# A change to a kernel

A Trainium2 kernel in raw Bass. Each change is traced through the code before it is run; then its result is given, and at the end why.

## The inputs

From the reference program:

~~~python
kernel_name = 'mk_decoder_postln_d2_seqx_r4_c6d460'
~~~

The reference program's inputs, by name, type and shape:

~~~text
x: float32 [4, 512, 512]
ctx_1024: float32 [4, 512, 256]
L0_attn_q_w: float32 [512, 512]
L0_attn_q_b: float32 [512]
L0_attn_k_w: float32 [512, 512]
L0_attn_k_b: float32 [512]
L0_attn_v_w: float32 [512, 512]
L0_attn_v_b: float32 [512]
L0_attn_o_w: float32 [512, 512]
L0_attn_o_b: float32 [512]
L0_xattn_in_proj_w: float32 [512, 256]
L0_xattn_conv_w: float32 [512, 1, 4]
L0_xattn_conv_b: float32 [512]
L0_xattn_x_proj_w: float32 [48, 512]
L0_xattn_dt_proj_w: float32 [512, 16]
L0_xattn_dt_proj_b: float32 [512]
L0_xattn_A_log: float32 [512, 16]
L0_xattn_D: float32 [512]
L0_ffn_w_fc: float32 [1280, 512]
L0_ffn_w_proj: float32 [512, 1280]
L1_attn_weight_qkv: float32 [768, 512]
L1_attn_weight_proj: float32 [512, 512]
L1_xattn_Wq: float32 [512, 2048]
L1_xattn_Wk: float32 [256, 2048]
L1_xattn_Wv: float32 [256, 2048]
L1_xattn_Wo: float32 [2048, 512]
L1_xattn_gq: float32 [128]
L1_xattn_gk: float32 [128]
L1_ffn_lut: float32 [16]
L1_ffn_gate_idx: int32 [1376, 512]
L1_ffn_up_idx: int32 [1376, 512]
L1_ffn_down_idx: int32 [512, 1376]
~~~

## The kernel

This version passes the check below. Parts that the changes do not touch are left out, as marked.

~~~python
from contextlib import ExitStack
import numpy as np
import concourse.bass as bass
from concourse import mybir
F32 = mybir.dt.float32
I32 = mybir.dt.int32
U32 = mybir.dt.uint32
ALU = mybir.AluOpType
ACT = mybir.ActivationFunctionType
AX = mybir.AxisListType
P = 128
B, S, D = 4, 512, 512
KD = D // P
NT = S // P
CTX = 256
KC = CTX // P
H0 = 16
HD = D // H0
DI, NST, DTR, KW = 512, 16, 16, 4
KI = DI // P
# ... lines 21 to 36 left out
START = 1
STORED0 = 16
def after(c, per, k):
    return c * per + k
# ... lines 41 to 52 left out
def build(nc, io, stages=5):
# ... lines 54 to 57 left out
    with ExitStack() as ctx:
# ... lines 59 to 62 left out
        bank = [ctx.enter_context(nc.psum_tensor(f"bank{i}", [P, 512], F32)) for i in range(8)]
        sb = Space(nc, 16512)
        ident = sb("ident", [P, P])
        ones = sb("ones", [P, P])
# ... lines 67 to 69 left out
        xc = sb("xc", [P, 2, NT, D])
        xT = sb("xT", [P, KD, S])
        xo = sb("xo", [P, NT, D])
# ... lines 73 to 82 left out
        ln_sum = sem("ln_sum")
# ... lines 84 to 89 left out
        a_full = sem("a_full")
        a_done = sem("a_done")
        v_full = sem("v_full")
# ... lines 93 to 98 left out
        list4(*[("x", k) for k in range(KD)], *[("k", 0, t) for t in range(NT)], *[("v", 0, t) for t in range(NT)],
              ("q", 0), ("kT", 0))
        for hh in range(XH):
# ... lines 102 to 106 left out
                list4(*[("v", hh // 4 + 1, t) for t in range(NT)])
            if hh + 1 < XH:
                list4(("kT", hh + 1))
            list4(*[("pT", hh, k) for k in range(NT)])
            if hh % 4 == 2 and hh // 4 < 3:
# ... lines 112 to 117 stand in the diff
        L0 = [16 * n for n in (16, 2, 2, 5, 2)]
        def x_count(n, i):
            return 16 * (n * B // 2 + i + 1)
        def hold(eng):
            eng.sem_inc(passed, 1)
        def ln_first(dve, T, k, free, psum, x, scalar=None):
            dve.wait_ge(ln_out, START + free)
            if scalar is None:
                dve.tensor_tensor(rsum[:, k, :], psum, x, ALU.add).then_inc(ln_sum, 1)
            else:
                dve.scalar_tensor_tensor(rsum[:, k, :], psum, scalar, x, ALU.mult, ALU.add)\
                    .then_inc(ln_sum, 1)
            dve.wait_ge(ln_sum, START + T + 1)
            dve.bn_stats(st6[:, k, 0:6], rsum[:, k, :]).then_inc(ln_stats, 1)
            dve.wait_ge(ln_stats, START + T + 1)
            hold(dve)
            dve.bn_aggr(mv[:, k, :], st6[:, k, 0:6]).then_inc(ln_moments, 1)
        def ln_pool(pool, T, k):
            pool.wait_ge(ln_moments, START + T + 1)
            hold(pool)
            pool.tensor_scalar(rstd[:, k, 1:2], mv[:, k, 1:2], LN_EPS, None, ALU.add).then_inc(ln_eps, 1)
            pool.wait_ge(ln_eps, START + T + 1)
            pool.tensor_tensor(rstd[:, k, 0:1], rstd[:, k, 1:2], mhalf[:, 0:1], ALU.pow).then_inc(ln_rstd, 1)
        def ln_last(dve, T, k, dst):
            dve.wait_ge(ln_rstd, START + T + 1)
            dve.tensor_scalar(dst, rsum[:, k, :], mv[:, k, 0:1], rstd[:, k, 0:1],
                              ALU.subtract, ALU.mult).then_inc(ln_out, 1)
        s1 = Space(nc, shared_end)
        wq = s1("wq", [P, KD, D]); wk = s1("wk", [P, KD, D])
        wv = s1("wv", [P, KD, D]); wo = s1("wo", [P, KD, D])
        w_in = s1("w_in", [P, KC, DI])
        w_xp = s1("w_xp", [P, KI, DTR + 2 * NST])
        w_dt = s1("w_dt", [DTR, DI])
        qb = s1("qb", [P, KD]); qbn = s1("qbn", [P, KD])
        rows = s1("rows", [1, 3, D])
        cw = s1("cw", [P, KI, KW]); cb = s1("cb", [P, KI])
        dtb = s1("dtb", [P, KI]); Dc = s1("Dc", [P, KI])
        A = s1("A", [P, KI, NST])
        ctxT = s1("ctxT", [P, KC, S])
        xpad = s1("xpad", [P, KI, S + KW - 1])
# ... lines 158 to 164 stand in the diff
        va = s1("va", [P, NT, 4, P + 2])
        kvb = s1("kvb", [P, 4, P]); ksb = s1("ksb", [P, 4, H0])
        zr = s1("zr", [H0, S])
        er = s1("er", [P, 2, 2, S])
        attnT = xT
        e_t = yacc
        x1 = xo
# ... lines 172 to 174 left out
        xdbl_full = sem("xdbl_full"); xdbl_copied = sem("xdbl_copied"); xdbl_stored = sem("xdbl_stored")
        b_loaded = [sem("b_loaded0"), sem("b_loaded1")]
        sp_e = sem("sp_e"); sp_l = sem("sp_l"); sp_d = sem("sp_d"); sp_s = sem("sp_s")
        sp_a = sem("sp_a"); dt_ready = sem("dt_ready"); du_ready = sem("du_ready")
        neg_ready = sem("neg_ready"); qk_ready = sem("qk_ready"); v_ready = sem("v_ready")
        kv_ready = sem("kv_ready")
        z_full = sem("z_full"); z_eps = sem("z_eps"); z_ready = sem("z_ready")
        rz_ready = sem("rz_ready"); attn_ready = sem("attn_ready")
        dA_ready = sem("dA_ready"); dBu_ready = sem("dBu_ready")
        scanned = sem("scanned"); hC_ready = sem("hC_ready"); y_part = sem("y_part"); y_added = sem("y_added")
        silu_ready = sem("silu_ready"); y_sum = sem("y_sum"); y_gated = sem("y_gated")
        NU = (NST // 2) * KI
        NA1, NV1 = 28, 16
        s2 = Space(nc, shared_end)
        w1 = s2("w1", [P, KD, F0]); w2 = s2("w2", [P, KF0, D])
        am = s2("am", [P, 2, 4])
        hT = s2("hT", [P, KF0, S]); hr = s2("hr", [P, 2, S])
# ... lines 192 to 257 left out
        def _(sp):
# ... lines 259 to 279 left out
            for n, name in enumerate(("k_b", "v_b", "o_b")):
                sp.dma_start(rows[:, n, :], io[name].rearrange("(a d) -> a d", a=1)).then_inc(stage_loaded[0], 16)
            sp.dma_start(cw[:], io["conv_w"].rearrange("(k p) n -> p k n", p=P)).then_inc(stage_loaded[0], 16)
            sp.dma_start(A[:], io["A_log"].rearrange("(k p) n -> p k n", p=P)).then_inc(stage_loaded[0], 16)
            with sp.Fori(0, B // 2) as i:
                for p in range(2):
                    c = 2 * i + p
                    sp.wait_ge(ln_sum, START + after(c, 8, 0))
# ... lines 288 to 291 left out
                    sp.wait_ge(xdbl_copied, START + c + 1)
                    sp.dma_start(bc_dram[bass.ds(c, 1), :, :, :].rearrange("a e n s -> (a e n) s"),
                                 xdbl[DTR:DTR + 2 * NST, :]).then_inc(xdbl_stored, 16)
                    sp.wait_ge(xdbl_stored, START + 16 * (c + 1))
                    hold(sp)
                    for q in range(NST // 2):
                        sp.wait_ge(hC_ready, START + after(c, NU, max(0, (q - 1) * KI)))
# ... lines 299 to 342 left out
        @block.tensor
        def _(pe):
            def group(dst, pairs, inc=None):
                for k, (l, r) in enumerate(pairs):
                    m = pe.matmul(dst, l, r, start=(k == 0), stop=(k == len(pairs) - 1))
# ... lines 348 to 355 stand in the diff
                pe.wait_ge(loaded, START + count)
                for k in range(KD):
                    d = a_bank(n, c, k0 + k)
                    for t in range(NT):
                        m = pe.transpose(d[:, t * P:(t + 1) * P], src[:, t, k * P:(k + 1) * P], ident[:, :])
                    m.then_inc(a_full, 1)
# ... lines 362 to 365 left out
            with pe.Fori(0, B // 2) as i:
                for p in range(2):
                    c = 2 * i + p
                    pe.wait_ge(ctx_loaded, START + 16 * (c + 1))
                    for et in range(KI):
                        d = a_bank(0, c, et)
# ... lines 372 to 418 stand in the diff
                group(bank[6][:, 0:2], [(ones[:, :], am[:, 0, 0:2])], abs_all)
                pe.wait_ge(tern, START + 2)
                with pe.Fori(0, B // 2) as i:
                    for p in range(2):
                        c = 2 * i + p
                        turn(1, c, 0, xc[:, p], x_loaded[p], x_count(1, i))
                        a_ready(1, c, 3)
                        for f in range(KF0):
                            d = a_bank(1, c, 4 + f)
                            group(d[:, :], [(w1[:, k, f * P:(f + 1) * P], xT[:, k, :]) for k in range(KD)], a_full)
                        pe.wait_ge(h_ready, START + after(c, KF0, KF0))
                        pe.wait_ge(ln_sum, START + T0[1] + after(c, 4, 0))
                        for t in range(NT):
                            group(bank[4 + t][:, :], [(hT[:, f, t * P:(t + 1) * P], w2[:, f, :]) for f in range(KF0)], v_full)
            if stages >= 3:
                pe.wait_ge(stage_loaded[2], START + L0[2])
                with pe.Fori(0, B // 2) as i:
                    for p in range(2):
                        c = 2 * i + p
                        turn(2, c, 0, xc[:, p], x_loaded[p], x_count(2, i))
                        a_ready(2, c, 3)
                        for b in range(B):
                            for n in range(2):
                                d = a_bank(2, c, 4 + 2 * b + n)
                                group(d[:, 0:QKV // 2], [(xT[:, k, b * P:(b + 1) * P], wqkv[:, k, n * QKV // 2:(n + 1) * QKV // 2])
                                                         for k in range(KD)], a_full)
                        pe.wait_ge(ln_sum, START + T0[2] + after(c, 4, 0))
                        for b in range(B):
# ... lines 447 to 451 left out
                            m.then_inc(a_full, 1)
                            a_ready(2, c, 12 + b)
                            group(bank[4 + b][:, :], [(at3T[:, k, b * P:(b + 1) * P], wpr[:, k, :]) for k in range(KD)], v_full)
            if stages >= 4:
                pe.wait_ge(stage_loaded[3], START + L0[3])
                with pe.Fori(0, B // 2) as i:
                    for p in range(2):
                        c = 2 * i + p
                        def bank4(*name):
                            k = TILES4[name]
                            pe.wait_ge(a_done, START + A0[3] + after(c, PER_A[3], max(0, k - 2)))
# ... lines 463 to 476 left out
                        def turn_keys(hh):
# ... lines 478 to 481 left out
                            m.then_inc(a_full, 1)
# ... lines 483 to 493 left out
                        def turn_weights(hh):
                            pe.wait_ge(p_ready, START + after(c, 4 * XH, 4 * hh + 4))
                            for k in range(NT):
# ... lines 497 to 499 left out
                                m.then_inc(a_full, 1)
# ... lines 501 to 506 left out
                        for k in range(KD):
# ... lines 508 to 510 left out
                            m.then_inc(a_full, 1)
# ... lines 512 to 534 left out
                        pe.wait_ge(ln_sum, START + T0[3] + after(c, 4, 0))
                        for hh in range(XH):
                            pe.wait_ge(wo_loaded[hh % 2], START + 16 * after(c, XH // 2, hh // 2 + 1))
                            for t in range(NT):
                                m = pe.matmul(bank[4 + t][:, :], oT[:, hh, t * P:(t + 1) * P], woh[:, hh % 2, :],
                                              start=(hh == 0), stop=(hh == XH - 1))
                                if hh == XH - 1:
                                    m.then_inc(v_full, 1)
                                elif t == NT - 1:
                                    m.then_inc(wo_used, 1)
            if stages >= 5:
                pe.wait_ge(stage_loaded[4], START + L0[4])
                with pe.Fori(0, B // 2) as i:
                    for p in range(2):
                        c = 2 * i + p
                        turn(4, c, 0, xc[:, p], x_loaded[p], x_count(4, i))
                        a_ready(4, c, 3)
                        for f, f0, fw in tiles(F1):
                            d = a_bank(4, c, 4 + f)
                            group(d[0:fw, :], [(wg[:, k, f0:f0 + fw], xT[:, k, :]) for k in range(KD)], a_full)
                            pe.wait_ge(h5_ready, START + after(c, KF1, max(0, f - 1)))
                            pe.wait_ge(ln_sum, START + T0[4] + after(c, 4, 0))
                            group(bank[6 + f % 2][0:fw, :], [(wu[:, k, f0:f0 + fw], xT[:, k, :]) for k in range(KD)], v_full)
                        pe.wait_ge(h5_ready, START + after(c, KF1, KF1))
                        pe.wait_ge(down_loaded, START + 32)
                        for t in range(NT):
                            pe.wait_ge(ln_sum, START + T0[4] + after(c, 4, max(0, t - 1)))
                            group(bank[4 + t % 2][:, :], [(h5[0:fw, f, t * P:(t + 1) * P], wdn[0:fw, f, :])
                                                          for f, _, fw in tiles(F1)], v_full)
        @block.scalar
# ... lines 565 to 571 stand in the diff
            act.activation(A[:, :, :], A[:, :, :], ACT.Exp).then_inc(A_exp, 1)
            act.wait_ge(pads_set, START + 3)
            act.wait_ge(A_neg, START + 2)
            with act.Fori(0, B // 2) as i:
                for p in range(2):
# ... lines 577 to 581 left out
                    act.wait_ge(ln_sum, START + after(c, 8, 0))
                    for k in range(KD):
                        d = filled(0, c, 4 + k)
                        bring(xT[:, k, :], d[:, :])
                    def exp_relu(j, k, bias, minus):
                        d = filled(0, c, k)
                        act.wait_ge(qk_ready, START + after(c, 8, max(0, j - 1)))
                        act.activation(er[:, j % 2, 0, :], d[:, :], ACT.Relu, scale=-1.0, bias=minus).then_inc(neg_ready, 1)
                        act.activation(er[:, j % 2, 1, :], d[:, :], ACT.Relu, bias=bias)
                        act.wait_ge(neg_ready, START + after(c, 8, j + 1))
                        act.activation(er[:, j % 2, 0, :], er[:, j % 2, 0, :], ACT.Exp, scale=-1.0).then_inc(a_done, 1)
                    for et in range(KI):
                        act.wait_ge(conv_done, START + after(c, KI, et + 1))
                        act.activation(u[:, et, :], h[:, et // 2, et % 2, :], ACT.Silu, bias=cb[:, et:et + 1]).then_inc(u_ready, 1)
                    act.wait_ge(xdbl_full, START + c + 1)
                    act.wait_ge(xdbl_stored, START + 16 * c)
                    act.activation(xdbl[:, :], bank[6][0:DTR + 2 * NST, :], ACT.Copy).then_inc(xdbl_copied, 1)
                    for et in range(KI):
                        d = filled(0, c, 8 + et)
                        act.activation(dt[:, et, :], d[:, :], ACT.Relu, bias=dtb[:, et:et + 1])
                        act.activation(e_t[:, et, :], d[:, :], ACT.Abs, bias=dtb[:, et:et + 1]).then_inc(a_done, 1)
                    for et in range(KI):
                        act.wait_ge(a_done, START + A0[0] + after(c, PER_A[0], 8 + et + 1))
                        act.activation(e_t[:, et, :], e_t[:, et, :], ACT.Exp, scale=-1.0).then_inc(sp_e, 1)
                    for et in range(KI):
                        act.wait_ge(sp_e, START + after(c, KI, et + 1))
                        act.activation(du[:, et, :], e_t[:, et, :], ACT.Ln, bias=1.0).then_inc(sp_l, 1)
                    for q in range(NST // 2):
                        for et in range(KI):
                            U = q * KI + et
                            if q == 0:
                                act.wait_ge(dt_ready, START + after(c, KI, et + 1))
                            act.wait_ge(scanned, START + after(c, NU, max(0, U - 1)))
# ... lines 615 to 618 left out
                            if U < 8:
                                if U < KD:
                                    exp_relu(U, 12 + U, qb[:, U:U + 1], qbn[:, U:U + 1])
                                else:
                                    exp_relu(U, 12 + U, 0.0, 0.0)
# ... lines 624 to 630 stand in the diff
                                    bring(er[:, g // 2, g % 2, :], d[:, :])
                    for et in range(KI):
                        act.wait_ge(ln_out, START + after(c, 8, 4))
                        act.activation(xT[:, et, :], x1[:, et, :], ACT.Silu).then_inc(silu_ready, 1)
            if stages >= 2:
                act.wait_ge(ln_sum, START + after(B, 8, -4))
# ... lines 637 to 639 left out
                with act.Fori(0, B // 2) as i:
                    for p in range(2):
                        c = 2 * i + p
                        for k in range(KD):
                            d = filled(1, c, k)
                            bring(xT[:, k, :], d[:, :])
                        for f in range(KF0):
                            d = filled(1, c, 4 + f)
                            act.wait_ge(h_ready, START + after(c, KF0, max(0, f - 1)))
                            act.activation(hr[:, f % 2, :], d[:, :], ACT.Relu, scale=am[:, 1, 0:1]).then_inc(a_done, 1)
            if stages >= 3:
                act.wait_ge(stage_loaded[2], START + L0[2])
                with act.Fori(0, B // 2) as i:
                    for p in range(2):
                        c = 2 * i + p
                        for k in range(KD):
                            d = filled(2, c, k)
                            bring(xT[:, k, :], d[:, :])
# ... lines 658 to 670 left out
                        act.wait_ge(ln_sum, START + T0[2] + after(c, 4, 0))
# ... lines 672 to 683 left out
            if stages >= 4:
                act.wait_ge(stage_loaded[3], START + L0[3])
                act.wait_ge(g2_ready, START + 1)
                with act.Fori(0, B // 2) as i:
                    for p in range(2):
                        c = 2 * i + p
                        def got(*name):
                            k = TILES4[name]
                            act.wait_ge(a_full, START + A0[3] + after(c, PER_A[3], k + 1))
# ... lines 693 to 732 left out
            if stages >= 5:
                act.wait_ge(a_done, START + A0[4])
# ... lines 735 to 743 left out
                with act.Fori(0, B // 2) as i:
                    for p in range(2):
# ... lines 746 to 749 left out
                        for f, f0, fw in tiles(F1):
                            d = filled(4, c, 4 + f)
                            act.wait_ge(h5_ready, START + after(c, KF1, max(0, f - 1)))
                            act.activation(sg[0:fw, f % 2, :], d[0:fw, :], ACT.Silu).then_inc(a_done, 1)
        @block.vector
        def _(dve):
            def norms(n, c, psum_of, x_of, dst_of, k0, v0, scalar=None, between=()):
                def first(t):
                    dve.wait_ge(v_full, START + V0[n] + after(c, PER_V[n], v0 + t + 1))
                    ln_first(dve, T0[n] + after(c, PER_T[n], k0 + t), t % 2, T0[n] + after(c, PER_T[n], max(0, k0 + t - 1)), psum_of(t), x_of(t), scalar)
                def last(t):
                    ln_last(dve, T0[n] + after(c, PER_T[n], k0 + t), t % 2, dst_of(t))
                first(0)
                for step in between:
                    step()
                for t in range(1, NT):
                    first(t)
                    last(t - 1)
                last(NT - 1)
            dve.memset(mhalf[:, :], -0.5)
            dve.memset(ones[:, :], 1.0).then_inc(ones_set, 1)
            dve.memset(xpad[:, :, 0:KW - 1], 0.0).then_inc(pads_set, 1)
            dve.memset(dA[:, :, :, 0:1], 0.0).then_inc(pads_set, 1)
            dve.memset(va[:, :, :, P:P + 2], 1.0).then_inc(pads_set, 1)
            dve.wait_ge(A_exp, START + 1)
            dve.tensor_scalar(A[:, :, :], A[:, :, :], -1.0, None, ALU.mult).then_inc(A_neg, 1)
            dve.tensor_scalar(qbn[:, :], qb[:, :], -1.0, None, ALU.mult).then_inc(A_neg, 1)
            dve.wait_ge(consts_in, START + 48)
            with dve.Fori(0, B // 2) as i:
                for p in range(2):
                    c = 2 * i + p
                    for et in range(KI):
                        cv = h[:, et // 2, et % 2, :]
                        dve.wait_ge(a_done, START + A0[0] + after(c, PER_A[0], et + 1))
                        dve.wait_ge(y_part, START + after(c, NU, 0))
                        dve.tensor_scalar(cv, xpad[:, et, KW - 1:KW - 1 + S], cw[:, et, KW - 1:KW], None, ALU.mult)\
                            .then_inc(conv_step, 1)
                        for j in range(KW - 2, -1, -1):
                            dve.wait_ge(conv_step, START + after(c, 3 * KI, 3 * et + KW - 1 - j))
                            dve.scalar_tensor_tensor(cv, xpad[:, et, j:j + S], cw[:, et, j:j + 1], cv, ALU.mult, ALU.add)\
# ... lines 790 to 800 stand in the diff
                        dve.wait_ge(dBu_ready, START + after(c, NU, U + 1))
                        hf = h[:, s, :, :].rearrange("p n s -> p (n s)")
                        dve.tensor_tensor_scan(hf, dA[:, s, :, :].rearrange("p n s -> p (n s)"), hf, 0.0,
                                               ALU.mult, ALU.add).then_inc(scanned, 1)
                        if et == 0:
# ... lines 806 to 818 stand in the diff
                            j = U - 1
# ... lines 820 to 859 stand in the diff
                    dve.tensor_reduce(am[:, 0, n:n + 1], w[:, :, :].rearrange("p k n -> p (k n)"), AX.X, ALU.add,
                                      apply_absolute_value=True).then_inc(abs_sum, 1)
                dve.wait_ge(abs_all, START + 1)
                dve.tensor_scalar(am[:, 1, 0:2], bank[6][:, 0:2], 1.0 / (D * F0), 1e-5, ALU.mult, ALU.max).then_inc(thr_set, 1)
                dve.wait_ge(thr_set, START + 1)
                dve.tensor_scalar(am[:, 1, 2:4], am[:, 1, 0:2], 0.7, None, ALU.mult).then_inc(thr_set, 1)
                dve.wait_ge(thr_set, START + 2)
                dve.tensor_scalar(am[:, 0, 2:4], am[:, 1, 2:4], -1.0, None, ALU.mult).then_inc(thr_set, 1)
# ... lines 868 to 876 left out
                with dve.Fori(0, B // 2) as i:
                    for p in range(2):
                        c = 2 * i + p
                        for f in range(KF0):
                            dve.wait_ge(a_done, START + A0[1] + after(c, PER_A[1], 4 + f + 1))
                            dve.tensor_tensor(hT[:, f, :], hr[:, f % 2, :], hr[:, f % 2, :], ALU.mult).then_inc(h_ready, 1)
                        dve.wait_ge(stored, STORED0 + 16 * B + 16 * c)
                        norms(1, c, lambda t: bank[4 + t][:, :], lambda t: xc[:, p, t, :], lambda t: xo[:, t, :], 0, 0,
                              scalar=am[:, 1, 1:2])
            if stages >= 3:
                dve.wait_ge(stage_loaded[2], START + L0[2])
                with dve.Fori(0, B // 2) as i:
                    for p in range(2):
                        c = 2 * i + p
                        def scores(b):
                            s = sc[:, b * H0:(b + 1) * H0, 0:b + 1]
                            dve.wait_ge(sm_sub, START + after(c, B, 0))
                            for a in range(b + 1):
                                n = pairs_to(b) + a
                                dve.wait_ge(pr_ready, START + after(c, PAIRS, n + 1))
                                dve.tensor_reduce(s[:, :, a], prod[:, n % 2, :, :, :].rearrange("p g r d -> p (g r) d"),
                                                  AX.X, ALU.add).then_inc(sc_ready, 1)
# ... lines 899 to 907 left out
                        def attend(b):
                            s, r = sce[:, b * H0:(b + 1) * H0, 0:b + 1], ssum[:, b * H0:(b + 1) * H0]
                            dve.wait_ge(sm_exp, START + after(c, B, b + 1))
                            dve.tensor_reduce(r, s, AX.X, ALU.add).then_inc(sm_sum, 1)
                            dve.wait_ge(sm_sum, START + after(c, B, b + 1))
                            dve.reciprocal(r, r).then_inc(sm_one, 1)
                            dve.wait_ge(sm_one, START + after(c, B, b + 1))
                            dve.tensor_tensor(s, s, r.rearrange("p (n a) -> p n a", a=1).to_broadcast([P, H0, b + 1]),
                                              ALU.mult).then_inc(p3_ready, 1)
                            dve.wait_ge(a_done, START + A0[2] + after(c, PER_A[2], 0))
                            dve.wait_ge(p3_ready, START + after(c, B, b + 1))
                            dst = at3[:, b, :].rearrange("p (g r d) -> p g r d", g=KVH, r=QPK)
                            dve.tensor_tensor(dst, weight(b, 0), part(0, (QPK + 1) * HD, 1).to_broadcast([P, KVH, QPK, HD]), ALU.mult)\
                                .then_inc(at_first, 1)
                            dve.wait_ge(at_first, START + after(c, B, b + 1))
                            for a in range(1, b + 1):
                                n = adds_to(b) + a - 1
                                dve.wait_ge(pv_ready, START + after(c, ADDS, n + 1))
                                dve.wait_ge(at_added, START + after(c, ADDS, n))
                                dve.tensor_tensor(dst, dst, pv[:, n % 2, :, :, :], ALU.add).then_inc(at_added, 1)
# ... lines 928 to 937 left out
            if stages >= 4:
# ... lines 939 to 965 left out
                with dve.Fori(0, B // 2) as i:
                    for p in range(2):
                        c = 2 * i + p
                        def key_norms(g):
                            for t in range(NT):
# ... lines 971 to 974 left out
                                dve.tensor_tensor(rsum[:, t % 2, :], kt4[:, t, :], kt4[:, t, :], ALU.mult).then_inc(k_square, 1)
# ... lines 976 to 979 left out
                            dve.tensor_scalar(kss[:, :, :], kss[:, :, :], 1.0 / XD, LN_EPS, ALU.mult, ALU.add).then_inc(k_mean, 1)
                        def key_scale(g):
                            dve.wait_ge(k_pow, START + after(c, 4, g + 1))
                            for t in range(NT):
                                v = kt4[:, t, :].rearrange("p (n d) -> p n d", d=XD)
                                dve.tensor_tensor(v, v, kss[:, t, :].rearrange("p (n a) -> p n a", a=1).to_broadcast([P, 4, XD]),
                                                  ALU.mult).then_inc(k_scaled, 1)
                        def query_mean(hh):
                            dve.wait_ge(rq_full, START + after(c, XH, hh + 1))
                            dve.wait_ge(p_exp, START + after(c, 4 * XH, max(0, 4 * hh - 4)))
                            dve.tensor_scalar(rq[:, hh % 2, 0, :], bank[3][:, 0:4], 1.0 / XD, LN_EPS, ALU.mult, ALU.add).then_inc(rq_raw, 1)
# ... lines 991 to 993 left out
                        for hh in range(XH):
                            for t in range(NT):
                                n = 4 * hh + t
                                dve.wait_ge(v_full, START + V0[3] + after(c, PER_V[3], n + 1))
                                dve.tensor_reduce(sm4[:, t:t + 1], bank[4 + t][:, :], AX.X, ALU.max).then_inc(max_ready, 1)
# ... lines 999 to 1001 left out
                                dve.scalar_tensor_tensor(sm4[:, 4 + t:5 + t], sm4[:, t:t + 1], -1.0, rq[:, hh % 2, 1, t:t + 1],
                                                         ALU.mult, ALU.mult).then_inc(nmax_ready, 1)
                            for t in range(NT):
# ... lines 1005 to 1008 left out
                                dve.tensor_scalar(p4[:, t, :], p4[:, t, :], sm4[:, 12 + t:13 + t], None, ALU.mult).then_inc(p_ready, 1)
# ... lines 1010 to 1017 left out
                        norms(3, c, lambda t: bank[4 + t][:, :], lambda t: xc[:, p, t, :], lambda t: xo[:, t, :], 0, 4 * XH)
            if stages >= 5:
                dve.wait_ge(stage_loaded[4], START + L0[4])
                with dve.Fori(0, B // 2) as i:
                    for p in range(2):
                        c = 2 * i + p
                        for f, f0, fw in tiles(F1):
                            dve.wait_ge(a_done, START + A0[4] + after(c, PER_A[4], 4 + f + 1))
                            dve.wait_ge(v_full, START + V0[4] + after(c, PER_V[4], f + 1))
                            dve.tensor_tensor(h5[0:fw, f, :], bank[6 + f % 2][0:fw, :], sg[0:fw, f % 2, :], ALU.mult).then_inc(h5_ready, 1)
                        dve.wait_ge(stored, STORED0 + 64 * B + 16 * c)
                        norms(4, c, lambda t: bank[4 + t % 2][:, :], lambda t: xc[:, p, t, :], lambda t: xo[:, t, :], 0, KF1)
        @block.gpsimd
        def _(pool):
            def store_chunk(n, c):
                view = places_of if n == 2 else rows_of
                pool.wait_ge(ln_out, START + T0[n] + after(c, PER_T[n], PER_T[n]))
                pool.dma_start(view(kept[n] if n + 1 < stages else out, c), xo[:, :, :]).then_inc(stored, 16)
            for one in sems:
                if one is not stored:
                    pool.sem_inc(one, START)
            pool.dma_start(hexp[:, :], io["c_hexp"]).then_inc(stored, 16)
            pool.wait_ge(ones_set, START + 1)
            with pool.Fori(0, B // 2) as i:
# ... lines 1042 to 1052 stand in the diff
                    def input_of(U):
                        q, et = U // KI, U % KI
                        if et == 0:
                            pool.wait_ge(b_loaded[q % 2], START + after(c, 128, 32 * (q // 2 + 1)))
                        if q == 0:
                            pool.wait_ge(du_ready, START + after(c, KI, et + 1))
# ... lines 1059 to 1076 stand in the diff
            for n in range(1, min(stages, 5)):
                with pool.Fori(0, B // 2) as i:
                    for p in range(2):
                        c = 2 * i + p
                        if n == 2:
                            def scores_of(b):
                                for a in range(b + 1):
                                    m = pairs_to(b) + a
                                    if a == 0:
                                        pool.wait_ge(a_done, START + A0[2] + after(c, PER_A[2], 4 + 2 * b + 2))
                                    pool.wait_ge(sc_ready, START + after(c, PAIRS, max(0, m - 1)))
                                    pool.tensor_tensor(prod[:, m % 2, :, :, :], part(b, 0, QPK),
                                                       part(a, QPK * HD, 1).to_broadcast([P, KVH, QPK, HD]), ALU.mult).then_inc(pr_ready, 1)
                            def values_of(b):
                                for a in range(1, b + 1):
# ... lines 1092 to 1094 left out
                                    pool.tensor_tensor(pv[:, m % 2, :, :, :], weight(b, a),
                                                       part(a, (QPK + 1) * HD, 1).to_broadcast([P, KVH, QPK, HD]), ALU.mult).then_inc(pv_ready, 1)
# ... lines 1097 to 1103 left out
                        if n == 3:
# ... lines 1105 to 1109 left out
                            for hh in range(XH):
# ... lines 1111 to 1115 left out
                                pool.tensor_scalar(r[:, 1, :], r[:, 0, :], float(XD) ** -0.5, None, ALU.mult).then_inc(rq_pow, 1)
# ... lines 1117 to 1154 left out
~~~

## The check

Each version is built for the chip and then run in the instruction-level simulator with its race detector on. The run must end, and the outputs must be finite and agree with the reference within bounds. A version can fail by a data race, a semaphore race, a deadlock, NaN or inf, wrong values, a read of memory that it has not written, or a refusal by the build. The simulator fills memory that was never written with NaN and refuses most reads of bytes that still belong to an earlier tile. The race detector takes semaphore waits and drains, with what follows from them, as order. Queue order serves between TensorE's matmuls and transposes, except in the row-tile case below; on another engine it does not order a compute instruction's write after an earlier compute instruction's read, whatever the distance. It also counts as data races, when nothing orders them, two engines on one PSUM bank and 32-partition quadrant, reads included; two matmuls from different row tiles of one tiling mode into one bank and quadrant; and two Pool instructions in which different Q7 cores both read or both write the same 16 partitions, the cores being counted from each operand's start partition. A wait on an engine's compute instruction covers its earlier compute instructions. Most reads of SBUF or PSUM bytes last written under another tensor's name are refused, padding included.

## Change 1, to the kernel above

~~~diff
--- before.py
+++ after.py
@@ -112,6 +112,7 @@
                 list4(*[("k", hh // 4 + 1, t) for t in range(NT)])
         list4(("o", XH - 1))
         PER_A = [28, 4 + KF0, 16, len(TILES4), 4 + KF1]
+        RING = [2, 4, 4, 3, 4]
         PER_V = [16, 4, 4, 4 * XH + 4, KF1 + 4]
         PER_T = [8, 4, 4, 4, 4]
         A0, V0, T0 = ([sum(per[:n]) * B for n in range(6)] for per in (PER_A, PER_V, PER_T))
@@ -158,7 +159,7 @@
         u = s1("u", [P, KI, S]); dt = s1("dt", [P, KI, S]); du = s1("du", [P, KI, S])
         Bb = s1("Bb", [P, 2, 2, S]); Cb = s1("Cb", [P, 2, 2, S])
         dA = s1("dA", [P, 2, 2, S]); h = s1("h", [P, 2, 2, S])
-        yt = s1("yt", [P, 2, S]); yacc = s1("yacc", [P, KI, S])
+        yt = s1("yt", [P, 4, S]); yacc = s1("yacc", [P, KI, S])
         xdbl = s1("xdbl", [DTR + 2 * NST, S])
         qp = s1("qp", [P, KD, S])
         kp = s1("kp", [P, NT, D])
@@ -348,8 +349,8 @@
                 if inc is not None:
                     m.then_inc(inc, 1)
             def a_bank(n, c, k):
-                pe.wait_ge(a_done, START + A0[n] + after(c, PER_A[n], max(0, k - 3)))
-                return bank[k % 4]
+                pe.wait_ge(a_done, START + A0[n] + after(c, PER_A[n], max(0, k + 1 - RING[n])))
+                return bank[k % RING[n]]
             def a_ready(n, c, k):
                 pe.wait_ge(a_done, START + A0[n] + after(c, PER_A[n], k + 1))
             def turn(n, c, k0, src, loaded, count):
@@ -372,47 +373,76 @@
                         group(d[:, :], [(w_in[:, k, et * P:(et + 1) * P], ctxT[:, k, :]) for k in range(KC)], a_full)
                     turn(0, c, 4, xc[:, p], x_loaded[p], x_count(0, i))
                     pe.wait_ge(u_ready, START + after(c, KI, KI))
-                    group(bank[6][0:DTR + 2 * NST, :], [(w_xp[:, k, :], u[:, k, :]) for k in range(KI)], xdbl_full)
+                    pe.wait_ge(ln_sum, START + after(c, 8, 0))
+                    group(bank[2][0:DTR + 2 * NST, :], [(w_xp[:, k, :], u[:, k, :]) for k in range(KI)], xdbl_full)
                     pe.wait_ge(xdbl_copied, START + c + 1)
                     for et in range(KI):
                         d = a_bank(0, c, 8 + et)
                         group(d[:, :], [(w_dt[:, et * P:(et + 1) * P], xdbl[0:DTR, :])], a_full)
                     a_ready(0, c, 7)
-                    for ft in range(KD):
-                        d = a_bank(0, c, 12 + ft)
-                        group(d[:, :], [(wq[:, k, ft * P:(ft + 1) * P], xT[:, k, :]) for k in range(KD)], a_full)
-                    for n, w in ((0, wk), (1, wv)):
-                        for t in range(NT):
-                            d = a_bank(0, c, 16 + 4 * n + t)
+                    def project(n):
+                        d = a_bank(0, c, 12 + n)
+                        if n < KD:
+                            group(d[:, :], [(wq[:, k, n * P:(n + 1) * P], xT[:, k, :]) for k in range(KD)], a_full)
+                        else:
+                            t, m, w = n % NT, n // NT - 1, (wk, wv)[n // NT - 1]
                             group(d[:, :], [(xT[:, k, t * P:(t + 1) * P], w[:, k, :]) for k in range(KD)]
-                                  + [(ones[0:1, :], rows[0:1, n, :])], a_full)
-                    pe.wait_ge(a_done, START + after(c, PER_A[0], 24))
-                    pe.wait_ge(qk_ready, START + after(c, KD + NT, KD + NT))
-                    for g in range(4):
-                        if g >= 2:
-                            pe.wait_ge(kv_ready, START + after(c, 8, 2 * g - 2))
-                        group(bank[4 + g % 2][:, 0:P + 2], [(kp[:, t, g * P:(g + 1) * P], va[:, t, g, :]) for t in range(NT)], v_full)
-                    pe.wait_ge(kv_ready, START + after(c, 8, 8))
-                    group(bank[7][0:H0, :], [(ksb[:, g, :], qp[:, g, :]) for g in range(4)], z_full)
-                    pe.wait_ge(z_ready, START + c + 1)
-                    for g in range(4):
+                                  + [(ones[0:1, :], rows[0:1, m, :])], a_full)
+                    def keys_values(g):
+                        pe.wait_ge(a_done, START + after(c, PER_A[0], 24))
+                        pe.wait_ge(qk_ready, START + after(c, KD + NT, KD + NT))
+                        pe.wait_ge(kv_ready, START + after(c, 8, max(0, 2 * g - 2)))
+                        group(bank[2 + g % 2][:, 0:P + 2], [(kp[:, t, g * P:(g + 1) * P], va[:, t, g, :]) for t in range(NT)], v_full)
+                    def normalisers():
+                        pe.wait_ge(kv_ready, START + after(c, 8, 8))
+                        group(bank[2][0:H0, :], [(ksb[:, g, :], qp[:, g, :]) for g in range(4)], z_full)
+                    def spread(g):
+                        pe.wait_ge(z_ready, START + c + 1)
                         d = a_bank(0, c, 24 + g)
                         group(d[:, :], [(hexp[:, g * P:(g + 1) * P], zr[:, :])], a_full)
-                    for g in range(4):
-                        if g >= 2:
-                            pe.wait_ge(attn_ready, START + after(c, 4, g - 1))
-                        group(bank[4 + g % 2][:, :], [(kvb[:, g, :], qp[:, g, :])], v_full)
-                    pe.wait_ge(attn_ready, START + after(c, 4, 4))
-                    for t in range(NT):
-                        if t >= 2:
-                            pe.wait_ge(ln_sum, START + after(c, 8, t - 1))
-                        group(bank[4 + t % 2][:, :], [(attnT[:, k, t * P:(t + 1) * P], wo[:, k, :]) for k in range(KD)]
+                    def attend(g):
+                        pe.wait_ge(attn_ready, START + after(c, 4, max(0, g - 1)))
+                        group(bank[2 + g % 2][:, :], [(kvb[:, g, :], qp[:, g, :])], v_full)
+                    def project_out(t):
+                        pe.wait_ge(attn_ready, START + after(c, 4, 4))
+                        pe.wait_ge(ln_sum, START + after(c, 8, max(0, t - 1)))
+                        group(bank[2 + t % 2][:, :], [(attnT[:, k, t * P:(t + 1) * P], wo[:, k, :]) for k in range(KD)]
                               + [(ones[0:1, :], rows[0:1, 2, :])], v_full)
+                    pe.wait_ge(y_sum, START + after(c, KI, 0))
+                    project(0)
+                    project(1)
+                    for U in range(NU):
+                        if U + 2 < KD + 2 * NT:
+                            project(U + 2)
+                        if U == 12:
+                            keys_values(0)
+                            keys_values(1)
+                        if U == 14:
+                            keys_values(2)
+                            keys_values(3)
+                        if U == 16:
+                            normalisers()
+                        if U == 18:
+                            for g in range(4):
+                                spread(g)
+                                if g < 2:
+                                    attend(g)
+                        if U == 21:
+                            attend(2)
+                            attend(3)
+                        if U == 23:
+                            project_out(0)
+                            project_out(1)
+                        if U in (25, 27):
+                            project_out((U - 21) // 2)
+                        pe.wait_ge(y_part, START + after(c, NU, U + 1))
+                        pe.matmul(bank[4 + U % KI][:, :], ident[:, :], yt[:, U % 4, :], start=(U < KI), stop=(U >= NU - KI))\
+                            .then_inc(y_added, 1)
                     pe.wait_ge(y_gated, START + after(c, KI, KI))
                     for t in range(NT):
                         pe.wait_ge(ln_sum, START + after(c, 8, 4 + max(0, t - 1)))
                         for k in range(KI):
-                            m = pe.transpose(bank[4 + t % 2][:, k * P:(k + 1) * P], yacc[:, k, t * P:(t + 1) * P], ident[:, :])
+                            m = pe.transpose(bank[2 + t % 2][:, k * P:(k + 1) * P], yacc[:, k, t * P:(t + 1) * P], ident[:, :])
                         m.then_inc(v_full, 1)
             if stages >= 2:
                 pe.wait_ge(abs_sum, START + 2)
@@ -565,7 +595,7 @@
         def _(act):
             def filled(n, c, k):
                 act.wait_ge(a_full, START + A0[n] + after(c, PER_A[n], k + 1))
-                return bank[k % 4]
+                return bank[k % RING[n]]
             def bring(dst, src, **more):
                 act.activation(dst, src, ACT.Copy, **more).then_inc(a_done, 1)
             act.wait_ge(stage_loaded[0], START + L0[0])
@@ -624,7 +654,7 @@
                             elif U < 12:
                                 d = filled(0, c, 12 + U)
                                 bring(va[:, U - 8, :, 0:P], d[:, :].rearrange("p (g e) -> p g e", g=4))
-                            if U == 17:
+                            if U == 19:
                                 act.wait_ge(qk_ready, START + after(c, 8, 8))
                                 for g in range(4):
                                     d = filled(0, c, 24 + g)
@@ -790,11 +820,16 @@
                                 .then_inc(conv_step if j else conv_done, 1)
                     for et in range(KI):
                         dve.wait_ge(sp_e, START + after(c, KI, et + 1))
-                        dve.wait_ge(sp_a, START + after(c, KI, max(0, et - 1)))
-                        dve.tensor_scalar(yt[:, et % 2, :], e_t[:, et, :], 1.0, -1.0, ALU.add, ALU.add).then_inc(sp_d, 1)
+                        dve.tensor_scalar(yt[:, et, :], e_t[:, et, :], 1.0, -1.0, ALU.add, ALU.add).then_inc(sp_d, 1)
                         dve.wait_ge(sp_d, START + after(c, KI, et + 1))
-                        dve.scalar_tensor_tensor(yt[:, et % 2, :], yt[:, et % 2, :], -1.0, e_t[:, et, :], ALU.mult, ALU.add)\
+                        dve.scalar_tensor_tensor(yt[:, et, :], yt[:, et, :], -1.0, e_t[:, et, :], ALU.mult, ALU.add)\
                             .then_inc(sp_s, 1)
+                    for et in range(KI):
+                        dve.wait_ge(sp_l, START + after(c, KI, et + 1))
+                        dve.wait_ge(sp_s, START + after(c, KI, et + 1))
+                        dve.tensor_tensor(du[:, et, :], du[:, et, :], yt[:, et, :], ALU.add).then_inc(sp_a, 1)
+                        dve.wait_ge(sp_a, START + after(c, KI, et + 1))
+                        dve.tensor_tensor(dt[:, et, :], dt[:, et, :], du[:, et, :], ALU.add).then_inc(dt_ready, 1)
                     def unit(U):
                         q, et, s = U // KI, U % KI, U % 2
                         dve.wait_ge(dA_ready, START + after(c, NU, U + 1))
@@ -806,13 +841,10 @@
                             dve.wait_ge(b_loaded[q % 2], START + after(c, 128, 32 * (q // 2 + 1)))
                         dve.wait_ge(scanned, START + after(c, NU, U + 1))
                         dve.tensor_tensor(h[:, s, :, :], h[:, s, :, :], Cb[:, q % 2, :, :], ALU.mult).then_inc(hC_ready, 1)
-                        if q:
-                            dve.wait_ge(y_added, START + after(c, NU - KI, max(0, U - KI - 1)))
-                        else:
-                            dve.wait_ge(dt_ready, START + after(c, KI, KI))
+                        dve.wait_ge(y_added, START + after(c, NU, max(0, U - 3)))
+                        dve.wait_ge(dt_ready, START + after(c, KI, KI))
                         dve.wait_ge(hC_ready, START + after(c, NU, U + 1))
-                        dve.tensor_tensor(yt[:, s, :] if q else yacc[:, et, :], h[:, s, 0, :], h[:, s, 1, :], ALU.add)\
-                            .then_inc(y_part, 1)
+                        dve.tensor_tensor(yt[:, U % 4, :], h[:, s, 0, :], h[:, s, 1, :], ALU.add).then_inc(y_part, 1)
                     for U in range(NU):
                         unit(U)
                         if 1 <= U <= KD + NT:
@@ -820,40 +852,41 @@
                             dve.wait_ge(a_done, START + A0[0] + after(c, PER_A[0], 12 + j + 1))
                             dst = qp[:, j, :] if j < KD else kp[:, j - KD, :]
                             dve.tensor_tensor(dst, er[:, j % 2, 0, :], er[:, j % 2, 1, :], ALU.add).then_inc(qk_ready, 1)
-                        if U == 14:
-                            for g in range(4):
-                                b = bank[4 + g % 2]
+                        if U in (13, 15):
+                            for g in (U - 13, U - 12):
+                                b = bank[2 + g % 2]
                                 dve.wait_ge(v_full, START + after(c, PER_V[0], g + 1))
                                 dve.tensor_tensor(kvb[:, g, :], b[:, 0:P], blockmask[:, :], ALU.mult).then_inc(kv_ready, 1)
                                 dve.tensor_scalar(ksb[:, g, :], hmask[:, g, :], b[:, P:P + 1], None, ALU.mult).then_inc(kv_ready, 1)
-                        if U == 16:
+                        if U == 17:
                             dve.wait_ge(z_full, START + c + 1)
-                            dve.tensor_scalar(zr[:, :], bank[7][0:H0, :], 1e-6, None, ALU.add).then_inc(z_eps, 1)
+                            dve.tensor_scalar(zr[:, :], bank[2][0:H0, :], 1e-6, None, ALU.add).then_inc(z_eps, 1)
                             dve.wait_ge(z_eps, START + c + 1)
                             dve.reciprocal(zr[:, :], zr[:, :]).then_inc(z_ready, 1)
-                        if U == 19:
-                            for g in range(4):
+                        if U in (20, 22):
+                            for g in (U - 20, U - 19):
                                 dve.wait_ge(v_full, START + after(c, PER_V[0], 4 + g + 1))
                                 dve.wait_ge(a_done, START + A0[0] + after(c, PER_A[0], 24 + g + 1))
-                                dve.tensor_tensor(attnT[:, g, :], bank[4 + g % 2][:, :], er[:, g // 2, g % 2, :], ALU.mult)\
+                                dve.tensor_tensor(attnT[:, g, :], bank[2 + g % 2][:, :], er[:, g // 2, g % 2, :], ALU.mult)\
                                     .then_inc(attn_ready, 1)
-                        if U in (22, 24, 26, 28):
-                            t = (U - 22) // 2
+                        if U in (26, 28, 30):
+                            t = (U - 26) // 2
                             dve.wait_ge(stored, STORED0 + 16 * c)
                             ln_last(dve, after(c, 8, t), t % 2, x1[:, t, :])
-                        if U in (20, 22, 24, 26):
-                            t = (U - 20) // 2
+                        if U in (24, 26, 28, 30):
+                            t = (U - 24) // 2
                             dve.wait_ge(v_full, START + after(c, PER_V[0], 8 + t + 1))
-                            ln_first(dve, after(c, 8, t), t % 2, after(c, 8, max(0, t - 1)), bank[4 + t % 2][:, :], xc[:, p, t, :])
-                    for et in range(KI):
-                        dve.wait_ge(y_added, START + after(c, NU - KI, NU - 2 * KI + et + 1))
-                        dve.scalar_tensor_tensor(yacc[:, et, :], u[:, et, :], Dc[:, et:et + 1], yacc[:, et, :],
+                            ln_first(dve, after(c, 8, t), t % 2, after(c, 8, max(0, t - 1)), bank[2 + t % 2][:, :], xc[:, p, t, :])
+                    ln_last(dve, after(c, 8, 3), 1, x1[:, 3, :])
+                    for et in range(KI):
+                        dve.wait_ge(y_added, START + after(c, NU, NU - KI + et + 1))
+                        dve.scalar_tensor_tensor(yacc[:, et, :], u[:, et, :], Dc[:, et:et + 1], bank[4 + et][:, :],
                                                  ALU.mult, ALU.add).then_inc(y_sum, 1)
                     for et in range(KI):
                         dve.wait_ge(y_sum, START + after(c, KI, et + 1))
                         dve.wait_ge(silu_ready, START + after(c, KI, et + 1))
                         dve.tensor_tensor(yacc[:, et, :], yacc[:, et, :], xT[:, et, :], ALU.mult).then_inc(y_gated, 1)
-                    norms(0, c, lambda t: bank[4 + t % 2][:, :], lambda t: x1[:, t, :], lambda t: xo[:, t, :], 4, 12)
+                    norms(0, c, lambda t: bank[2 + t % 2][:, :], lambda t: x1[:, t, :], lambda t: xo[:, t, :], 4, 12)
             if stages >= 2:
                 dve.wait_ge(stage_loaded[1], START + L0[1])
                 for n, w in ((0, w1), (1, w2)):
@@ -1042,11 +1075,6 @@
                 for p in range(2):
                     c = 2 * i + p
                     for et in range(KI):
-                        pool.wait_ge(sp_l, START + after(c, KI, et + 1))
-                        pool.wait_ge(sp_s, START + after(c, KI, et + 1))
-                        pool.tensor_tensor(du[:, et, :], du[:, et, :], yt[:, et % 2, :], ALU.add).then_inc(sp_a, 1)
-                        pool.wait_ge(sp_a, START + after(c, KI, et + 1))
-                        pool.tensor_tensor(dt[:, et, :], dt[:, et, :], du[:, et, :], ALU.add).then_inc(dt_ready, 1)
                         pool.wait_ge(dt_ready, START + after(c, KI, et + 1))
                         pool.wait_ge(u_ready, START + after(c, KI, KI))
                         pool.tensor_tensor(du[:, et, :], dt[:, et, :], u[:, et, :], ALU.mult).then_inc(du_ready, 1)
@@ -1059,18 +1087,12 @@
                         pool.wait_ge(y_part, START + after(c, NU, max(0, U - 1)))
                         pool.tensor_tensor(h[:, U % 2, :, :], du[:, et:et + 1, :].to_broadcast([P, 2, S]),
                                            Bb[:, q % 2, :, :], ALU.mult).then_inc(dBu_ready, 1)
-                    def add_part(U):
-                        pool.wait_ge(y_part, START + after(c, NU, U + 1))
-                        pool.wait_ge(y_added, START + after(c, NU - KI, max(0, U - 2 * KI + 1)))
-                        pool.tensor_tensor(yacc[:, U % KI, :], yacc[:, U % KI, :], yt[:, U % 2, :], ALU.add).then_inc(y_added, 1)
-                    for U in range(NU + 2):
-                        if U - 2 >= KI:
-                            add_part(U - 2)
-                        if U in (22, 24, 26, 28):
-                            t = (U - 22) // 2
+                    for U in range(NU):
+                        if U in (26, 28, 30):
+                            t = (U - 26) // 2
                             ln_pool(pool, after(c, 8, t), t % 2)
-                        if U < NU:
-                            input_of(U)
+                        input_of(U)
+                    ln_pool(pool, after(c, 8, 3), 1)
                     for t in range(NT):
                         ln_pool(pool, after(c, 8, 4 + t), t % 2)
                     store_chunk(0, c)
~~~

### Trace

1. Hunks in order.
- `RING = [2, 4, 4, 3, 4]` is added.
- `yt` grows from [P, 2, S] to [P, 4, S].
- `a_bank`: wait count `k + 1 - RING[n]`, bank `k % RING[n]`; stage 0 cycles over banks 0 and 1.
- TensorE stage 0: the `xdbl_full` group moves from bank 6 to bank 2 behind `ln_sum`; attention work moves to banks 2 and 3, spread over the U loop; an identity matmul sums `yt` into banks 4 to 7 and increments `y_added`; the transposes move to banks 2 and 3.
- `filled` takes `RING`.
- ScalarE: the spread copies move from U 17 to U 19.
- VectorE: four `yt` slots; the `sp_a` and `dt_ready` adds arrive from GpSimd.
- `unit` always writes `yt[:, U % 4, :]`; `y_added` counts 32 a chunk.
- VectorE attention and norm steps: new U values, banks 2 and 3; `y_sum` reads `bank[4 + et]`.
- GpSimd loses the two adds and `add_part`; `ln_pool` moves to U 26, 28, 30 and after the loop.

2. Does SBUF still fit? Printed `s1` tensors in bytes a partition: four weights 32768, `w_in` 4096, `w_xp` 768, `w_dt` 2048, `rows` 6144, `qb`/`qbn`/`cw`/`cb`/`dtb`/`Dc`/`A` 400, `ctxT` 4096, `xpad` 8240, `u`/`dt`/`du` 24576, `Bb`/`Cb`/`dA`/`h` 32768, `yt` 8192, `yacc` 8192, `xdbl` 2048, `qp`/`kp` 16384, `va` 8320, `kvb`/`ksb`/`zr` 4352, `er` 8192: 171584. The printed shared part is 16512 + 1024 + 32768 = 50304, giving 221888. From their uses, `rsum` needs 4096, `hexp` 2048, `blockmask` 512 and `hmask` 256, giving 228800. The Trainium skill, "SBUF — State Buffer", gives 224 KiB active, 229376 bytes, which leaves 576 for `mhalf`, `st6`, `mv`, `rstd` and padding. Those declarations and `Space` are left out; the printed lines show no overflow, though the margin is thin.

3. Can the two-bank ring overwrite an unread tile? For k = 2 the wait is `a_done` ≥ START + 1, so tile 0 has left bank 0. For k = 27 it is START + 26, which frees tile 25 in bank 1. For k = 0 and 1 of chunk 1 it is START + 28, all of chunk 0. For RING 4, `k + 1 - 4` equals the old `k - 3`. `filled` picks the same bank, so producer and consumer agree.

4. Who reads the `xdbl_full` group? TensorE now writes `group(bank[2][0:DTR + 2 * NST, :], ..., xdbl_full)`. The ScalarE reader is printed outside every hunk and is unchanged: `act.activation(xdbl[:, :], bank[6][0:DTR + 2 * NST, :], ACT.Copy).then_inc(xdbl_copied, 1)`. The two ScalarE hunks touch only `filled` and `if U == 19`.

Who writes bank 6 before that read in chunk 0? The ring uses banks 0 and 1, attention uses 2 and 3. The first printed write to bank 6 is the identity matmul at U = 2 (`4 + 2 % 4`), which stands after `pe.wait_ge(xdbl_copied, START + c + 1)` and so after the read. The `abs_all` group on bank 6 belongs to the next stage. Lines 362 to 365 are left out. On the printed lines, the copy reads partitions 0 to 47 of a bank that nothing has written, on every schedule. If the read were let through, the NaN fill would pass into `xdbl`, then `dt`, `Bb` and `Cb`. The read itself is ordered against the U = 2 write, so it is not a race.

5. Is bank 2 or 3 written under a reader? `keys_values(2)` waits `kv_ready` ≥ 2, both reads of g = 0; g = 3 waits 4. `normalisers` waits `kv_ready` ≥ 8. `attend(0)` follows `spread(0)`, whose `z_ready` wait follows the read of `bank[2][0:H0, :]`. `attend(2)` waits `attn_ready` ≥ 1, `attend(3)` ≥ 2. `project_out(0)` and `(1)` wait `attn_ready` ≥ 4; t = 2 waits `ln_sum` ≥ 1, t = 3 ≥ 2. The first transposes wait `ln_sum` ≥ 4, and the next chunk's `xdbl_full` group waits 8c. Each reuse has its wait.

6. Do the `v_full` counts match? The order is four `keys_values`, four `attend`, four `project_out`, four transposes: 16, equal to `PER_V[0]`, at offsets 0, 4, 8 and 12 as VectorE waits for them.

7. Are the `yt` slots and banks 4 to 7 safe? `unit(4)` waits `y_added` ≥ 1, the matmul that read slot 0; `unit(31)` waits 28, the U = 27 matmul on slot 3. `unit(0)` waits `dt_ready` ≥ 4, which follows the last add reading `yt`. The next chunk's writes of `yt` follow the wait for `y_added` ≥ 32 at et = 3. Each bank starts at U < 4 and stops at U ≥ 28, one group a bank. The read of `bank[4 + et]` waits 29 + et, its last matmul, and `pe.wait_ge(y_sum, START + after(c, KI, 0))` holds the restart. The `scalar_tensor_tensor` has one PSUM input, as the Trainium skill, "PSUM — Partial Sum Buffer", allows for VectorE. The write of `yacc` follows ScalarE's `Ln` read of `e_t` through `sp_l`.

8. Do the moved adds keep their order? They wait `sp_l`, `sp_s` and `sp_a` as on GpSimd. `sp_l` comes from a later ScalarE instruction than the `Relu` that writes `dt`, so it covers it. The dropped `sp_a` wait guarded a two-slot reuse, and four slots for four et need none.

9. Can the interleaving deadlock? `project(U + 2)` needs tile 12 + U consumed; `exp_relu(U)` needs `qk_ready` ≥ U − 1, made after `unit(U - 1)`, which needs `y_added` ≥ U − 4, already issued. At U = 18 `spread(2)` needs `a_done` ≥ 25 from ScalarE's U = 19, which needs `scanned` ≥ 18. `unit(20)` needs `y_added` ≥ 17, and VectorE then waits for `attend(0)` and `attend(1)`, both issued before `spread(2)`. `ln_last` at U = 26 needs `ln_pool` at GpSimd's U = 26, which needs `ln_moments` from U = 24. The fourth pair sits after both loops. No cycle forms.

10. Weighing. The semaphore counts and bank reuse close on printed waits. The space total is tight but not shown to exceed the limit; an overflow would refuse the build before anything else. The certain fault is the ScalarE copy left on `bank[6]` while its producer moved to `bank[2]`. It is met in chunk 0, ahead of the U loop. The forecast is a failure on that read of unwritten PSUM, with NaN in `xdbl` as the alternative form of the report.

Verdict before the run: it reads memory that it has not written, or goes out of bounds (chance of passing: 2 in 100).

### Result

The version read memory that it had not written, or went out of bounds.

~~~text
RuntimeError: Attempt to read data for psum tensor bank6 (id: 7) accessed memory that's uninitialized
~~~

## Trying a fix

Step 4 already found this fault. The message's `bank6` is the bank that ScalarE's copy into `xdbl` still names, while the `xdbl_full` group fills `bank[2]`. The repair must make the copy read bank 2; returning the group to bank 6 would undo a move of the change.

~~~diff
--- before.py
+++ after.py
@@ -626,5 +626,5 @@
                     act.wait_ge(xdbl_full, START + c + 1)
                     act.wait_ge(xdbl_stored, START + 16 * c)
-                    act.activation(xdbl[:, :], bank[6][0:DTR + 2 * NST, :], ACT.Copy).then_inc(xdbl_copied, 1)
+                    act.activation(xdbl[:, :], bank[2][0:DTR + 2 * NST, :], ACT.Copy).then_inc(xdbl_copied, 1)
                     for et in range(KI):
                         d = filled(0, c, 8 + et)
~~~

The copy waits `xdbl_full`, so bank 2 is written, and TensorE waits `xdbl_copied` before its next write there; the `ln_sum` wait puts earlier VectorE reads of bank 2 before the group. No count or space total changes, and the kernel was built before the failure. What remains is a second fault in the later interleaving that the early stop hid; the printed waits show none, so a pass is likely. Chance of passing: 86 in 100.

The patched version passed the check.

The run confirms that the printed waits around `bank[2]` hold in the simulator and that no later fault was hidden; the patched version was not run on a chip. The patch cures the fault by giving the copy the bank that its producer fills. It adds no wait and gives up no part of the change. The printed code shows no other reader left on an old bank.

## Why change 1 failed

The deciding rule is the check's: most reads of memory that was never written are refused, this ScalarE copy's among them. Before the change the same ScalarE line was right, because the `xdbl_full` group wrote the bank that it reads.

A chip would be harmed (not run): the Trainium skill, "PSUM — Partial Sum Buffer", says PSUM keeps earlier contents, so stale values would enter `xdbl` and then `dt`; later chunks would copy the previous chunk's sums.

The trace in hindsight. Step 4 decided it and holds. The sums in step 2 recount to 171584, 50304, 221888 and 228800, but the last rests on sizes inferred from the uses of `rsum`, `hexp`, `blockmask` and `hmask`, whose declarations are left out. Step 4 leaned on the left-out TensorE lines not writing the bank that the copy reads, which the message confirms. The run settles the space doubt, since the kernel built, and shows that the report came as an uninitialized read rather than NaN. The patched version passed with the waits of steps 3, 5, 7 and 9 unchanged.

To carry over. When a change reassigns PSUM banks, take each moved matmul group by its semaphore, here `xdbl_full`, and check the bank named by every instruction that waits on it, including readers on other engines that stand outside the diff.
